# A change to a kernel

A Trainium2 kernel in raw Bass. Each change is traced through the code before it is run; then its result is given, and at the end why.

## The inputs

From the reference program:

~~~python
kernel_name = 'mk_decoder_preln_d2_seqx_r8_b347c3'
~~~

The reference program's inputs, by name, type and shape:

~~~text
x: float32 [16, 128, 256]
ctx_2048: float32 [16, 128, 256]
mask_BxS2_bk0: bool [16, 128]
L0_attn_w_qkv: float32 [768, 256]
L0_attn_b_qkv: float32 [768]
L0_attn_w_o: float32 [256, 256]
L0_attn_b_o: float32 [256]
L0_xattn_ssm_kernel: float32 [16, 256]
L0_xattn_D: float32 [16]
L0_ffn_router_w: float32 [8, 256]
L0_ffn_w1: float32 [8, 256, 256]
L0_ffn_v1: float32 [8, 256, 256]
L0_ffn_w2: float32 [8, 256, 256]
L0_ffn_shared_gate: float32 [256, 256]
L0_ffn_shared_up: float32 [256, 256]
L0_ffn_shared_down: float32 [256, 256]
L1_attn_Wq: float32 [256, 256]
L1_attn_bq: float32 [256]
L1_attn_Wk: float32 [256, 256]
L1_attn_bk: float32 [256]
L1_attn_Wv: float32 [256, 256]
L1_attn_bv: float32 [256]
L1_ffn_w1: float32 [1024, 256]
L1_ffn_b1: float32 [1024]
L1_ffn_ln_g: float32 [1024]
L1_ffn_ln_b: float32 [1024]
L1_ffn_w2: float32 [256, 1024]
L1_ffn_b2: float32 [256]
~~~

## The kernel

This version passes the check below. Parts that the changes do not touch are left out, as marked.

~~~python
from contextlib import ExitStack
import concourse.bass as bass
from concourse import mybir
from concourse.bass import ds
P = 128
NB = 16
D = 256
KT = D // P
NH = 16
HD = D // NH
GR = 4
GH = NH // GR
VW = 32
NE = 8
# ... lines 15 to 18 left out
INNER = 1024
# ... lines 20 to 22 left out
ATT_SCALE = float(HD) ** -0.5
# ... lines 24 to 30 left out
AX = mybir.AxisListType
def wait(eng, sem, value):
    if isinstance(value, int) and value <= 0:
        return
    eng.wait_ge(sem, value)
def there(t):
    return not isinstance(t, int) or 0 <= t < NB
# ... lines 38 to 48 left out
def upto(n):
    return min(n, NB) if isinstance(n, int) else n
class Stage:
    def __init__(self, tensor, scalar, vector, gpsimd, x_ready=None, sync=None, summed=None,
                 scattered=None, zeroed=None, pool_zero=None, sync_weights=None, weights=None,
                 beside=None, done=None, mask=None, follow=None, start=None):
# ... lines 55 to 58 left out
        self.beside, self.done, self.mask, self.follow = beside, done, mask, follow
        self.start = start
def build(nc, a, out, stages=6):
    ctx = ExitStack()
    with ctx:
        def sb(name, cols, dt=F32, rows=P):
            return ctx.enter_context(nc.sbuf_tensor(name, [rows, cols], dt))[:, :]
        def sem(name):
            return ctx.enter_context(nc.semaphore(name))
# ... lines 68 to 78 left out
        WORK = 6144
        work = sb("work", WORK)
        BESIDE = 4672
        beside_xn = work[:, BESIDE:BESIDE + 2 * D]
# ... lines 83 to 87 left out
        xnT = sb("xnT", 2 * D)
        qk_cols = sb("qk_cols", 2 * 6)
        of_head = sb("of_head", GH)
        powers = sb("powers", 7)
        tick = sb("tick", 1)
        ticks = sb("ticks", 4)
        tick_act = sb("tick_act", 1)
        tick_pool = sb("tick_pool", 2)
        ident = sb("ident", P)
        row_bias = sb("row_bias", 3 * D)
        rw = sb("rw", KT * NE)
        SMALL = 2048
        small = sb("small", SMALL)
        tri = sb("tri", P)
# ... lines 102 to 108 stand in the diff
        ctxT3 = kt_x(ctxT, NB * P)
        ctxR3 = kt_x(xn_all, NB * P)
        w_qkv3 = [kt_x(w, 3 * D) for w in w_qkv]
        w_o3 = kt_x(w_o, D)
        w_sh_gu = kt_x(w_sh[:, 0:KT * 2 * D], 2 * D)
        w_sh_d = kt_x(w_sh[:, KT * 2 * D:], D)
        w_ex_gu = kt_x(w_ex[:, 0:KT * NE * 2 * NI], NE * 2 * NI)
        w_ex_d = kt_x(w_ex[:, KT * NE * 2 * NI:], NE * D)
        rw3 = kt_x(rw, NE)
# ... lines 118 to 126 left out
        w_o_loaded = sem("w_o_loaded")
# ... lines 128 to 136 left out
        block = ctx.enter_context(nc.Block())
        front_sem = [{k: sem(f"front{n}_" + k) for k in (
            "bn_done", "stats", "eps_done", "rstd", "xn", "xnT_ps", "xnT")} for n in range(2)]
        class Front:
            def __init__(self, which, tiles_before, x_ready, own_x=False, copies_before=None, xn=xn):
                self.base = tiles_before
                self.base_T = tiles_before if copies_before is None else copies_before
# ... lines 144 to 149 left out
                self.xn, self.xnT_ps, self.xnT = sems["xn"], sems["xnT_ps"], sems["xnT"]
# ... lines 151 to 158 left out
        def front_stats(dve, f, t, u):
            f.x_ready(dve, t)
            if f.own_x:
                dve.memset(f.ticks[:, 0:1], 0.0)
            dve.bn_stats(slot2(f.bn_buf, u, 6), tile_of(x, t)).then_inc(f.bn_done, 1)
            dve.wait_ge(f.bn_done, f.base + t + 1)
            dve.memset(f.ticks[:, 1:2], 0.0)
            dve.bn_aggr(slot2(f.mv_buf, u, 2), slot2(f.bn_buf, u, 6)).then_inc(f.stats, 1)
# ... lines 167 to 173 left out
        def front_xn(dve, f, t, u, readers=()):
            dve.wait_ge(f.rstd, f.base + t + 1)
            if f.turned:
                wait(dve, f.xnT_ps, f.base + t - 1)
            for s, v in readers:
                wait(dve, s, v)
            dve.tensor_scalar(slot2(f.xn_buf, u, D), tile_of(x, t), f.mean[u], f.rstd_v[u],
                              ALU.subtract, ALU.mult).then_inc(f.xn, 1)
        def front_transpose(pe, f, t, u, bank):
            pe.wait_ge(f.xn, f.base + t + 1)
            wait(pe, f.xnT, f.base_T + t)
            for c in range(KT):
                mm = pe.transpose(bank[:, c * P:(c + 1) * P],
                                  f.xn_buf[:, u * D + c * P:u * D + (c + 1) * P], ident)
            mm.then_inc(f.xnT_ps, 1)
        def front_copy(act, f, t, u, bank, free, freed):
            act.wait_ge(f.xnT_ps, f.base + t + 1)
            wait(act, free, freed)
            act.copy(slot2(xnT, u, D), bank[:, 0:D]).then_inc(f.xnT, 1)
        att_sem = {k: sem("att_" + k) for k in (
            "qv_ps", "v_ps", "k_ps", "q_sb", "k_sb", "v_sb", "s_ps", "mx", "sub", "exp", "pT_ps", "pT",
            "pv", "oT", "ot_ps", "rsum", "att", "attT_ps", "attT", "o_ps", "x_bias", "x_new", "ones")}
        def attention(layer, x_ready, before, beside, follow):
            f = Front(0, 2 * NB * layer, x_ready, copies_before=3 * NB * layer)
            s = att_sem
            B = NB * layer
            o = 0
            prob = [work[:, r * 512:(r + 1) * 512] for r in range(GR)]
            o += GR * 512
            qT = [kt_x(work[:, o + u * D:o + (u + 1) * D], P) for u in range(2)]
            o += 2 * D
            va = [work[:, o + u * NH * VW:o + (u + 1) * NH * VW].rearrange("p (h w) -> p h w", w=VW)
                  for u in range(2)]
            o += 2 * NH * VW
            att = work[:, o:o + D]
            o += D
            attT = kt_x(work[:, o:o + D], P)
            o += D
            oT = work[:, o:o + 512]
            o += 512
            mxs = work[:, o:o + 4 * GR]
            rsum = work[:, o + 16:o + 32]
            assert o + 32 <= BESIDE
# ... lines 217 to 233 stand in the diff
                                      ident)
                mm.then_inc(s["pT_ps"], 1)
            def pe_pv(pe, t, u, r):
                pe.wait_ge(s["pT"], 4 * B + 4 * t + r + 1)
                if r == 0:
                    pe.wait_ge(s["v_sb"], B + t + 1)
                    wait(pe, s["oT"], B + t)
                for k in range(GH):
                    mm = pe.matmul(O[VW * k:VW * k + VW, r * P:(r + 1) * P], va[u][:, GH * r + k, :],
                                   probT[r % 2][:, k * P:(k + 1) * P], start=True, stop=True,
                                   skip_group_check=True)
                mm.then_inc(s["pv"], 1)
            def pe_o_turn(pe, t):
                pe.wait_ge(s["oT"], B + t + 1)
                wait(pe, s["att"], B + t)
                for r in range(GR):
                    mm = pe.transpose(OT[:, r * P:(r + 1) * P], oT[:, r * P:(r + 1) * P], ident)
                mm.then_inc(s["ot_ps"], 1)
            def pe_q(pe, t, u):
                xT = lambda c: xnT[:, u * D + c * P:u * D + (c + 1) * P]
                pe.wait_ge(f.xnT, f.base_T + t + 1)
                wait(pe, s["q_sb"], 2 * B + 2 * t)
                wait(pe, s["v_sb"], B + t)
                for j in range(2):
                    for c in range(KT):
                        mm = pe.matmul(QV[:, j * P:(j + 1) * P], w[:, c, j * P:(j + 1) * P], xT(c),
                                  start=(c == 0), stop=(c == KT - 1), skip_group_check=True)
                mm.then_inc(s["qv_ps"], 1)
            def pe_v(pe, t, u):
                xT = lambda c: xnT[:, u * D + c * P:u * D + (c + 1) * P]
                pe.wait_ge(s["q_sb"], 2 * B + 2 * (t + 1))
                for c in range(KT):
                    mm = pe.matmul(QV[:, D:2 * D], xT(c), w[:, c, 2 * D:3 * D], start=(c == 0),
                                   stop=(c == KT - 1), skip_group_check=True)
                mm.then_inc(s["v_ps"], 1)
            def pe_k(pe, t, u):
                xT = lambda c: xnT[:, u * D + c * P:u * D + (c + 1) * P]
                wait(pe, s["k_sb"], 2 * B + 2 * t)
                if layer == 0:
                    wait(pe, s["x_new"], B + t - 3)
                for j in range(2):
                    for c in range(KT):
                        mm = pe.matmul(KO[:, j * P:(j + 1) * P], w[:, c, D + j * P:D + (j + 1) * P],
                                       xT(c), start=(c == 0), stop=(c == KT - 1),
                                       skip_group_check=True)
                mm.then_inc(s["k_ps"], 1)
            def pe_att_turn(pe, t, xnT_before):
                pe.wait_ge(s["att"], B + t + 1)
                wait(pe, s["attT"], 2 * t)
                wait(pe, f.xnT, f.base_T + xnT_before)
                for c in range(KT):
                    mm = pe.transpose(X[:, D + c * P:D + (c + 1) * P], att[:, c * P:(c + 1) * P], ident)
                mm.then_inc(s["attT_ps"], 1)
            def pe_out(pe, t, keys_before):
                pe.wait_ge(s["attT"], 2 * (t + 1))
                wait(pe, s["x_new"], B + t)
                wait(pe, s["k_sb"], 2 * B + 2 * keys_before)
                for c in range(KT):
                    mm = pe.matmul(KO[:, D:2 * D], attT[:, c, :], w_o3[:, c, :], start=(c == 0),
                                   stop=(c == KT - 1), skip_group_check=True)
# ... lines 294 to 345 stand in the diff
                front_transpose(pe, f, 0, 0, X)
                pe.wait_ge(attn_loaded[layer], 16)
                pe_q(pe, 0, 0)
                pe_v(pe, 0, 0)
# ... lines 350 to 365 stand in the diff
            def act_v(act, t, u):
                act.wait_ge(s["v_ps"], B + t + 1)
                wait(act, s["pv"], 4 * B + 4 * (t - 1))
                act.copy(va[u][:, :, 0:HD], QV[:, D:2 * D].rearrange("p (h w) -> p h w", w=HD)
                         ).then_inc(s["v_sb"], 1)
            def act_oT(act, t):
                act.wait_ge(s["pv"], 4 * B + 4 * (t + 1))
                wait(act, s["ot_ps"], B + t)
                act.copy(oT, O).then_inc(s["oT"], 1)
            def act_attT(act, t):
                act.wait_ge(s["attT_ps"], t + 1)
                wait(act, s["o_ps"], t)
                for c in range(KT):
# ... lines 379 to 403 stand in the diff
                before(act)
                act.wait_ge(s["ones"], 2 * layer + 2)
                front_copy(act, f, 0, 0, X, s["v_ps"], B)
                act_q(act, 0, 0)
                act_v(act, 0, 0)
# ... lines 409 to 427 stand in the diff
                        KO[:, c * P:(c + 1) * P].unsqueeze(1).broadcast_to([P, GH, P]),
                        bias[:, 2 + c:3 + c], of_head.unsqueeze(2).broadcast_to([P, GH, P]),
                        ALU.add, ALU.mult).then_inc(s["k_sb"], 1)
            def dve_att(dve, t):
                dve.wait_ge(s["ot_ps"], B + t + 1)
                dve.reciprocal(rsum, O3[:, :, HD]).then_inc(s["rsum"], 1)
                dve.wait_ge(s["rsum"], B + t + 1)
                if layer == 0:
                    wait(dve, s["attT_ps"], t)
                else:
                    wait(dve, s["x_new"], B + t)
                dve.tensor_tensor(att.rearrange("p (h w) -> p h w", w=HD), O3[:, :, 0:HD],
                                  rsum.unsqueeze(2).broadcast_to([P, NH, HD]),
                                  ALU.mult).then_inc(s["att"], 1)
            def dve_x(dve, t):
                dve.wait_ge(s["x_bias"], B + t + 1)
                dve.wait_ge(s["o_ps"], t + 1)
                dve.tensor_tensor(tile_of(x, t), tile_of(x, t), KO[:, D:2 * D], ALU.add
                                  ).then_inc(s["x_new"], 1)
            def pool_x(pool, t):
                pool.wait_ge(s["x_bias"], B + t + 1)
                pool.wait_ge(s["att"], B + t + 1)
                pool.tensor_tensor(tick_pool[:, 0:1], powers[:, 0:1], powers[:, 1:2], ALU.add
                                   )
# ... lines 452 to 474 stand in the diff
                for u in range(2):
                    dve.memset(va[u], 1.0).then_inc(s["ones"], 1)
                for t in range(2):
                    front_stats(dve, f, t, t)
                    front_xn(dve, f, t, t)
                    beside("dve", dve, t - 2)
                dve_keys(dve, 0, 0)
                pipeline(dve, lambda t, u, i: dve_body(dve, t, u, i), ahead=2, behind=BEHIND, first=6,
                         beside=lambda t: beside("dve", dve, t))
            def pool_body(pool, t, u, i):
                if there(t + 2):
                    front_rstd(pool, f, t + 2, u)
                if there(t):
                    pool.wait_ge(f.xn, f.base + t + 1)
                    if isinstance(t, int) and t == 0:
                        pool.wait_ge(rows_loaded, 16)
                    pool.tensor_tensor(tile_of(x, t), tile_of(x, t),
                                       row_bias[:, layer * D:(layer + 1) * D],
                                       ALU.add).then_inc(s["x_bias"], 1)
                follow("pool", pool, t, u, 0)
                if layer == 1 and there(t - 1):
# ... lines 496 to 505 left out
        def convolution(x_ready, before):
# ... lines 507 to 509 left out
            kv = [kt_x(work[:, u * 2048:(u + 1) * 2048], 1024) for u in range(2)]
            toep = [kt_x(work[:, 4096 + u * 512:4096 + (u + 1) * 512], D) for u in range(2)]
            prod = [work[:, 5120 + u * 512:5120 + (u + 1) * 512] for u in range(2)]
            def beside(name, eng, t, u, step, X=None, KO=None, keys_read=None):
                n, m = t - 3, t - 4
                if name == "dve" and there(n):
                    if step == 1:
                        front_stats(eng, f, n, 1 - u)
                    if step == 3:
                        front_xn(eng, f, n, 1 - u)
                if name == "pool" and there(n):
                    front_rstd(eng, f, n, 1 - u)
                if name == "pe" and step == 0 and there(m):
                    front_transpose(eng, f, m, u, X)
                if name == "act" and step == 1 and there(m):
                    eng.wait_ge(f.xnT_ps, m + 1)
                    eng.copy(xnT_all3[:, :, ds(m * P, P)], kt_x(X[:, 0:D], P)).then_inc(f.xnT, 1)
                if name == "pe" and step == "X read":
                    wait(eng, f.xnT, upto(t - 3))
# ... lines 529 to 533 left out
            def sync(sp):
                before(sp)
                sp.wait_ge(f.xnT, NB)
# ... lines 537 to 544 left out
            def tensor(pe):
                before(pe)
                pe.wait_ge(f.xnT, NB)
                with pe.Fori(0, CH // 2) as i:
                    for u in range(2):
# ... lines 550 to 552 left out
                        for o in range(4):
                            lt, half = o // 2, o % 2
                            pe.wait_ge(s["prod"], 4 * h + o + 1)
                            for c in range(1 - lt, KT):
                                mm = pe.matmul(ps[4 * u + o], toep[u][:, c, lt * P:(lt + 1) * P],
# ... lines 558 to 562 left out
            def pool_kv(pool, h, u, guard):
                src = ctxR3.rearrange("p c (b n) -> p c b n", n=P)
                for c in range(KT):
                    chan = src[:, c, :, ds(h * CD, CD)]
                    pool.tensor_tensor(
                        kv[u][:, c, :].rearrange("p (b i j) -> p b i j", i=CD, j=CD),
                        chan.unsqueeze(3).broadcast_to([P, NB, CD, CD]),
                        chan.unsqueeze(2).broadcast_to([P, NB, CD, CD]),
# ... lines 571 to 581 left out
            def dve_prod(dve, h, u, o):
# ... lines 583 to 586 left out
                dve.tensor_tensor(prod[o % 2].rearrange("p (b i j) -> p b i j", i=CD, j=CD),
                                  ps[4 * u + o].rearrange("p (b i j) -> p b i j", i=CD, j=CD),
                                  q[:, :, ds(h * CD, CD)].unsqueeze(3).broadcast_to([P, NB // 2, CD, CD]),
                                  ALU.mult).then_inc(s["prod"], 1)
            def dve_sum(dve, h, o):
# ... lines 592 to 594 left out
                dve.tensor_reduce(dst[:, :, ds(h * CD, CD)],
                                  prod[o % 2].rearrange("p (b i j) -> p b j i", i=CD, j=CD),
                                  AX.X, ALU.add).then_inc(s["sum"], 1)
            def vector(dve):
                dve.wait_ge(f.xnT, f.base_T + NB)
# ... lines 600 to 609 left out
            return Stage(follow=beside, sync=sync, tensor=tensor, scalar=scalar, vector=vector,
                                   gpsimd=gpsimd, summed=s["sum"])
        def experts(conv_done, beside_slots):
# ... lines 613 to 622 left out
            xs = [work[:, u * D:(u + 1) * D] for u in range(2)]
            oT = xs
            xsT = [work[:, 512 + u * D:512 + (u + 1) * D] for u in range(2)]
            silu = [work[:, 1024 + u * D:1024 + (u + 1) * D] for u in range(2)]
            h = [work[:, 1536 + u * D:1536 + (u + 1) * D] for u in range(2)]
            hT = [work[:, 2048 + u * D:2048 + (u + 1) * D] for u in range(2)]
            y = [work[:, 2560 + u * D:2560 + (u + 1) * D] for u in range(2)]
            sh_silu = [work[:, 1024 + c * 512:1024 + (c + 1) * 512] for c in range(2)]
            sh_h = work[:, 2048:2048 + 4 * 1024]
# ... lines 632 to 640 left out
            mx, m2, gate_e, gate, posf = cut(16), cut(16), cut(16), cut(16), cut(16)
# ... lines 642 to 647 left out
            RANK, COUNT = ps[2][:, 0:P], ps[3][:, 0:NE]
            def act_oT(act, t, u):
                wait(act, s["o_ps"], t - 1)
                act.copy(kt_x(oT[u], P), outT3[:, :, ds(t * P, P)]).then_inc(s["oT"], 1)
            def act_route(act, t, u, i):
                if there(t + 1):
                    act_oT(act, t + 1, 1 - u)
                if there(t - 2):
                    act.wait_ge(f.xnT_ps, f.base + t - 1)
                    wait(act, s["lg_ps"], t - 3)
                    act.copy(slot2(xnT, u, D), ps[2][:, 0:D]).then_inc(f.xnT, 1)
                    act.copy(xnT_all3[:, :, ds((t - 2) * P, P)], kt_x(ps[2][:, 0:D], P)
                             ).then_inc(f.xnT, 1)
                    act.copy(tile_of(xn_all, t - 2), slot2(xn, u, D)).then_inc(s["kept"], 1)
                if there(t - 3):
                    act.wait_ge(s["lg_ps"], t - 2)
                    act.copy(lg[:, ds((t - 3) * NE, NE)], ps[3][:, 0:NE]).then_inc(s["lg"], 1)
            def pe_route(pe, t, u, i):
                if there(t):
                    pe.wait_ge(s["oT"], t + 1)
                    wait(pe, s["x_conv"], t - 1)
                    for c in range(KT):
                        mm = pe.transpose(ps[u][:, c * P:(c + 1) * P], oT[u][:, c * P:(c + 1) * P], ident)
                    mm.then_inc(s["o_ps"], 1)
                if there(t - 2):
                    pe.wait_ge(f.xn, f.base + t - 1)
                    wait(pe, f.xnT, f.base_T + 2 * (t - 2))
                    for c in range(KT):
                        mm = pe.transpose(ps[2][:, c * P:(c + 1) * P],
                                          xn[:, u * D + c * P:u * D + (c + 1) * P], ident)
                    mm.then_inc(f.xnT_ps, 1)
                if there(t - 3):
                    pe.wait_ge(f.xnT, f.base_T + 2 * (t - 2))
                    wait(pe, s["lg"], t - 3)
                    for c in range(KT):
                        mm = pe.matmul(ps[3][:, 0:NE], xnT[:, (1 - u) * D + c * P:(1 - u) * D + (c + 1) * P],
                                       rw3[:, c, :], start=(c == 0), stop=(c == KT - 1))
                    mm.then_inc(s["lg_ps"], 1)
            def dve_route(dve, t, u, i):
                if there(t):
                    dve.wait_ge(s["o_ps"], t + 1)
                    dve.tensor_tensor(tile_of(x, t), tile_of(x, t), ps[u][:, 0:D],
                                      ALU.add).then_inc(s["x_conv"], 1)
                    front_stats(dve, f, t, u)
                if there(t - 1):
                    front_xn(dve, f, t - 1, 1 - u, [(s["kept"], t - 2)])
# ... lines 694 to 696 left out
            def dve_positions(dve):
# ... lines 698 to 702 left out
                bc = lambda ap: ap.unsqueeze(2).broadcast_to([P, NB, NE])
                rows = lambda ap, k: ap.unsqueeze(1).broadcast_to([P, k, NE])
                dve.wait_ge(s["lg"], NB)
                step(dve.tensor_reduce(mx, te(lg), AX.X, ALU.max))
                step(dve.tensor_tensor(te(eq), te(lg), bc(mx), ALU.is_equal))
                step(dve.tensor_tensor(te(pr), te(eq), rows(prefer, NB), ALU.mult))
                step(dve.tensor_reduce(m2, te(pr), AX.X, ALU.max))
# ... lines 710 to 714 left out
                step(dve.tensor_tensor(te(slot_prod), rows(slots_of, NE), te(lower), ALU.mult))
                step(dve.tensor_reduce(first_slot, te(slot_prod), AX.X, ALU.add))
                step(dve.tensor_scalar(first_row, first_slot, float(P), None, ALU.mult))
                step(dve.tensor_tensor(te(val), te(RANK), rows(first_row, NB), ALU.add))
                step(dve.tensor_tensor(te(val), te(val), te(onehot), ALU.mult))
                step(dve.tensor_reduce(posf, te(val), AX.X, ALU.add))
                dve.tensor_copy(pos, posf).then_inc(s["pos"], 1)
                step(dve.tensor_tensor(te(cmp), slot_no.unsqueeze(2).broadcast_to([P, NS, NE]),
                                       rows(first_slot, NS), ALU.is_ge))
                step(dve.tensor_reduce(esum, te(cmp), AX.X, ALU.add))
# ... lines 725 to 742 left out
            def pe_piece(pe, n, p):
                c, k = p // 2, p % 2
                pe.wait_ge([s["sh_silu"], s["sh_h"]][k], 2 * n + c + 1)
                if p == 0:
                    pe.wait_ge(f.xnT, f.base_T + 8 * n + 8)
                for kt in range(KT):
                    mm = pe.matmul(ps[4 + p], w_sh_gu[:, kt, k * D + c * P:k * D + (c + 1) * P],
# ... lines 750 to 752 left out
            def act_piece(act, n, p):
                if p % 2 == 0:
# ... lines 755 to 757 left out
                    act.activation(sh_silu[c], ps[4 + p], ACT.Silu).then_inc(s["sh_silu"], 1)
            def dve_piece(dve, n, p):
                if p % 2 == 1:
# ... lines 761 to 763 left out
                    dve.tensor_tensor(sh_h[:, ds(n * 1024 + c * 512, 512)], sh_silu[c], ps[4 + p],
# ... lines 765 to 774 left out
            def pe_shared(pe, first, last):
                for t in range(first, last):
# ... lines 777 to 779 left out
                    for c in range(KT):
                        o = n * 1024 + c * 512 + j * P
                        mm = pe.matmul(ps[t % 2][:, 0:D], sh_h[:, o:o + P],
                                       w_sh_d[:, c, :], start=(c == 0), stop=(c == KT - 1))
                    mm.then_inc(s["sh_y"], 1)
            def dve_shared(dve, first, last):
                for t in range(first, last):
                    dve.wait_ge(s["sh_y"], t + 1)
                    dve.tensor_tensor(tile_of(x, t), tile_of(x, t), ps[t % 2][:, 0:D],
# ... lines 789 to 801 left out
            in_range = lambda t: not isinstance(t, int) or 0 <= t < NS
# ... lines 803 to 805 left out
            def pe_turn_slot(pe, t, u, i):
                pe.wait_ge(s[f"xs{u}"], 16 * (i + 1))
                wait(pe, s["xsT"], t)
                for c in range(KT):
                    mm = pe.transpose(ps[4][:, c * P:(c + 1) * P], xs[u][:, c * P:(c + 1) * P], ident)
                mm.then_inc(s["xsT_ps"], 1)
            def pe_slot(pe, t, u, i):
# ... lines 813 to 819 left out
                if in_range(t - 1):
                    pe.wait_ge(s["h"], t)
                    wait(pe, s["hT"], t - 1)
                    for c in range(KT):
                        mm = pe.transpose(ps[5][:, c * P:(c + 1) * P], h[1 - u][:, c * P:(c + 1) * P], ident)
                    mm.then_inc(s["hT_ps"], 1)
                if in_range(t):
# ... lines 827 to 829 left out
                    for k in range(2):
                        for c in range(KT):
                            mm = pe.matmul(ps[2 * k + u][:, 0:NI], xsT[u][:, c * P:(c + 1) * P],
# ... lines 833 to 835 left out
                if in_range(t - 1):
                    pe.wait_ge(s["hT"], t)
                    wait(pe, s["y"], t - 2)
                    for c in range(KT):
                        mm = pe.matmul(ps[6 + 1 - u][:, 0:D], hT[1 - u][:, c * P:(c + 1) * P],
# ... lines 841 to 843 left out
            def act_turn(act, t, u):
                act.wait_ge(s["xsT_ps"], t + 1)
                wait(act, s["gu"], t - 1)
                act.copy(xsT[u], ps[4][:, 0:D]).then_inc(s["xsT"], 1)
            def act_slot(act, t, u, i):
                if in_range(t + 1):
                    act_turn(act, t + 1, 1 - u)
                if in_range(t - 1):
                    act.wait_ge(s["hT_ps"], t)
                    wait(act, s["y_ps"], t - 2)
                    act.copy(hT[1 - u], ps[5][:, 0:D]).then_inc(s["hT"], 1)
                if in_range(t):
                    act.wait_ge(s["gu"], t + 1)
                    wait(act, s["h"], t - 1)
                    act.activation(silu[u], ps[u][:, 0:NI], ACT.Silu).then_inc(s["silu"], 1)
            def dve_slot(dve, t, u, i):
                if in_range(t):
                    dve.wait_ge(s["silu"], t + 1)
                    wait(dve, s["hT_ps"], t - 1)
                    dve.tensor_tensor(h[u], silu[u], ps[2 + u][:, 0:NI], ALU.mult).then_inc(s["h"], 1)
                if in_range(t - 1):
                    dve.wait_ge(s["y_ps"], t)
                    if not isinstance(t, int) or t - 3 >= 0:
                        dve.wait_ge(s[f"stored{1 - u}"], 16 * (i - 1 + u))
                    dve.tensor_copy(y[1 - u], ps[6 + 1 - u][:, 0:D]).then_inc(s["y"], 1)
# ... lines 869 to 872 left out
            def pool_zero(pool):
                pool.memset(zeros, 0.0).then_inc(s["zero"], 1)
                pool.wait_ge(s["zero"], 1)
                pool.dma_start(sorted_x.rearrange("(s p) d -> p s d", p=P),
                               zeros.unsqueeze(1).broadcast_to([P, NS, D])).then_inc(s["zeroed"], 16)
# ... lines 878 to 927 left out
            def scalar(act):
                act.wait_ge(conv_done, 66)
                act.copy(tick_act, powers[:, 1:2]).then_inc(s["sh_silu"], 2)
                act_oT(act, 0, 0)
# ... lines 932 to 935 left out
                act.activation(gate_e, mx, ACT.Exp, scale=-1.0).then_inc(s["gate_exp"], 1)
# ... lines 937 to 971 left out
        def memory_attention(x_ready):
            f = Front(1, NB, x_ready, own_x=True, xn=beside_xn)
            s = {k: sem(f"mem_{k}") for k in (
                "mask_loaded", "mask", "s_ps", "masked", "nmax", "exp", "pT_ps", "pT", "r_ps",
                "inv", "scale", "x_new")}
            mask32 = work[:, 3072:3584].bitcast(I32)
# ... lines 978 to 981 left out
            sc = [work[:, o + u * P:o + (u + 1) * P] for u in range(2)]
            prob = [work[:, o + (2 + u) * P:o + (3 + u) * P] for u in range(2)]
            probT = [work[:, o + (4 + u) * P:o + (5 + u) * P] for u in range(2)]
            o += 6 * P
            assert o <= WORK
            nmax, esum, inv, scale = ([mem_cols[:, 2 * k + u:2 * k + u + 1] for u in range(2)]
                                      for k in range(4))
            valid = mem_cols[:, 8:8 + NB]
            def sync(sp):
                sp.dma_start(mask32, a["mask"].broadcast_to([P, NB * P // 4])
                             ).then_inc(s["mask_loaded"], 16)
            def mask(dve, t):
# ... lines 994 to 996 left out
                if t == 1:
                    dve.tensor_reduce(valid, mask8.rearrange("p (b k) -> p b k", k=P), AX.X, ALU.max
                                      ).then_inc(s["mask"], 1)
            def on_pe(pe, t, u, step, X, KO, keys_read):
                m, p = t - 3, t - 4
                if step == 0:
                    if there(m):
                        front_transpose(pe, f, m, 1 - u, X)
                    if there(p):
                        pe.wait_ge(s["exp"], p + 1)
                        wait(pe, s["pT"], p)
                        pe.transpose(X[:, D:D + P], prob[u], ident).then_inc(s["pT_ps"], 1)
                if step == 1 and there(m):
                    pe.wait_ge(f.xnT, f.base_T + m + 1)
# ... lines 1011 to 1017 left out
                    mm.then_inc(s["s_ps"], 1)
                if step == 3 and there(p):
                    pe.wait_ge(s["pT"], p + 1)
                    keys_read(t + 2)
                    wait(pe, s["masked"], upto(t - 2))
# ... lines 1023 to 1025 left out
                if step == "X read":
                    wait(pe, f.xnT, f.base_T + upto(t - 2))
                    wait(pe, s["pT"], upto(t - 3))
                if step == "KO read":
                    wait(pe, s["x_new"], upto(t - 4))
            def on_act(act, t, u, step, X):
                m, p = t - 3, t - 4
                if step == 1:
                    if there(p):
                        act.wait_ge(s["pT_ps"], p + 1)
                    if there(m):
                        act.wait_ge(f.xnT_ps, f.base + m + 1)
                        wait(act, s["s_ps"], m - 1)
                        act.copy(slot2(xnT2, 1 - u, D), X[:, 0:D]).then_inc(f.xnT, 1)
# ... lines 1040 to 1042 left out
                if step == 3 and there(m):
                    act.wait_ge(s["nmax"], m + 1)
                    wait(act, s["pT_ps"], m - 1)
                    wait(act, s["inv"], m - 1)
                    act.activation(prob[1 - u], sc[1 - u], ACT.Exp, bias=nmax[1 - u],
                                   accum_out=esum[1 - u]).then_inc(s["exp"], 1)
            def on_dve(dve, t, u, step, KO):
                n, m, p, q = t - 2, t - 3, t - 4, t - 5
                if step == 0 and there(q):
                    dve.wait_ge(s["scale"], q + 1)
# ... lines 1053 to 1057 left out
                if step == 2 and there(m):
                    dve.wait_ge(s["s_ps"], m + 1)
                    wait(dve, s["exp"], m - 1)
# ... lines 1061 to 1067 left out
                if step == 3:
                    if there(p):
                        dve.wait_ge(s["exp"], p + 1)
                        wait(dve, s["scale"], p - 1)
# ... lines 1072 to 1074 left out
            def beside(name, eng, t, u, step, X=None, KO=None, keys_read=None):
# ... lines 1076 to 1083 left out
                if name == "pool" and there(t - 4):
# ... lines 1085 to 1088 left out
                    eng.tensor_tensor(scale[u], inv[u], valid[:, ds(t - 4, 1)], ALU.mult
                                      ).then_inc(s["scale"], 1)
            return Stage(None, None, None, None, sync=sync, mask=mask, follow=beside,
                         x_ready=lambda eng, t: wait(eng, s["x_new"], t + 1))
        def feed_forward(x_ready, before):
# ... lines 1094 to 1105 left out
            rows = xn_all[:, 0:3 * INNER]
# ... lines 1107 to 1114 left out
            qT = [work[:, 3072 + u * 512:3072 + (u + 1) * 512].bitcast(BF16) for u in range(2)]
# ... lines 1116 to 1122 left out
            def sync(sp):
                sp.wait_ge(s["w_done"], 2)
                sp.dma_start(rows, a["ffn_rows"].partition_broadcast(P)).then_inc(s["rows_loaded"], 16)
# ... lines 1126 to 1129 left out
            def act_weights(act, t):
# ... lines 1131 to 1135 left out
                if t in (3, "later"):
                    act.wait_ge(s["w_chain"], 2)
                    k = 0 if t == 3 else 1
                    act.activation(w32[k], w32[k], ACT.Identity, bias=c_magic,
                                   scale=wscale[:, k:k + 1]).then_inc(s["w_scaled"], 1)
            def pe_weights(pe, t):
                if t == 2:
# ... lines 1143 to 1145 left out
                    pe.matmul(ps[7][:, D:D + 2], ones, wabs, start=True, stop=True).then_inc(s["w_tot"], 1)
# ... lines 1147 to 1199 left out
            def pool_unscale(pool, t, u, k, read):
                wait(pool, *read)
# ... lines 1202 to 1211 left out
            def act_first(act, t, u, i):
                if there(t + 1):
                    act_squares(act, t + 1, 1 - u)
                if there(t - 2):
# ... lines 1216 to 1219 left out
                    for j in range(2):
                        act.activation(H[:, ds((t - 2) * INNER + j * 512, 512)], HB[u][j],
                                       ACT.Silu, scale=unscale[u]).then_inc(s["silu"], 1)
                if there(t):
                    act.wait_ge(s["qT_ps"], t + 1)
                    wait(act, s["h_ps"], 2 * (t - 1))
                    act.activation(qT[u][:, 0:D], TB[u][:, 0:D], ACT.Identity, bias=c_nmagic
                                   ).then_inc(s["qT"], 1)
            def pe_first(pe, t, u, i):
                if there(t):
                    pe.wait_ge(s["rounded"], t + 1)
                    wait(pe, s["qT"], t - 1)
# ... lines 1232 to 1235 left out
                if there(t - 1):
# ... lines 1237 to 1241 left out
                    pe.wait_ge(s["qT"], t)
# ... lines 1243 to 1288 left out
            def act_int(act, t, u, half):
                act.activation(qT[u][:, half * 512:(half + 1) * 512], TB2[u][half], ACT.Identity,
                               bias=c_nmagic).then_inc(s["qT"], 1)
            def act_second(act, t, u, i):
# ... lines 1293 to 1308 left out
                if there(t):
                    act.wait_ge(s["ln"], t + 1)
                    wait(act, s["eps"], NB + t - 1)
                    wait(act, s["var"], min(t + 2, NB) if isinstance(t, int) else t + 2)
# ... lines 1313 to 1315 left out
            def pe_second(pe, t, u, i):
                if there(t - 2):
                    pe.wait_ge(s["qT"], NB + 2 * (t - 1))
# ... lines 1319 to 1323 left out
                if there(t - 1):
                    pe.wait_ge(s["rounded"], NB + t)
                    wait(pe, s["qT"], NB + 2 * (t - 2))
# ... lines 1327 to 1439 left out
        def sync_loads(sp):
# ... lines 1441 to 1450 left out
            sp.dma_start(w_o3, cp(a["w_o"])).then_inc(w_o_loaded, 16)
# ... lines 1452 to 1460 left out
            sp.dma_start(kt_x(ctx_sb, D), v3(a["ctx"])).then_inc(ctx_loaded, 16)
# ... lines 1462 to 1482 left out
        nothing = lambda eng: None
        def first_stores(name, eng, t):
            work = {0: hank_load, 3: hank_add, 4: hank_store, 5: moe.pool_zero}
# ... lines 1486 to 1528 left out
        def _(act):
            act.wait_ge(tick_made, 1)
            act.activation(tick_act, tick_act, ACT.Exp).then_inc(tick_made, 1)
# ... lines 1532 to 1543 left out
def layouts(v):
# ... lines 1545 to 1547 left out
    ctx = f["ctx_2048"]
# ... lines 1549 to 1586 left out
~~~

## The check

Each version is built for the chip and then run in the instruction-level simulator with its race detector on. The run must end, and the outputs must be finite and agree with the reference within bounds. A version can fail by a data race, a semaphore race, a deadlock, NaN or inf, wrong values, a read of memory that it has not written, or a refusal by the build. The simulator fills memory that was never written with NaN and refuses most reads of bytes that still belong to an earlier tile.

## Change 1, to the kernel above

~~~diff
--- before.py
+++ after.py
@@ -102,7 +102,8 @@
         tri_bf = sb("tri_bf", P, BF16)
         ones_bf = sb("ones_bf", P, BF16)
         slot_iota = sb("slot_iota", NS + NE + NE * NE)
-        ps = [ctx.enter_context(nc.psum_tensor(f"ps{k}", [P, 512], F32))[:, :] for k in range(8)]
+        psum = ctx.enter_context(nc.psum_tensor("ps", [P, 8 * 512], F32))[:, :]
+        ps = [psum[:, k * 512:(k + 1) * 512] for k in range(8)]
         kt_x = lambda ap, n: ap.rearrange("p (c n) -> p c n", n=n)
         xnT_all3 = kt_x(xnT_all, NB * P)
         outT3 = kt_x(outT, NB * P)
@@ -217,17 +218,20 @@
             kTm = [kt_x(outT[:, u * 1024:(u + 1) * 1024], 512) for u in range(2)]
             probT = [outT[:, 2048 + r * 512:2048 + (r + 1) * 512] for r in range(2)]
             S, T, OT, O, X, QV, KO = ps[0:2], ps[2], ps[3], ps[4], ps[5], ps[6], ps[7]
+            S2 = psum[:, 0:1024].rearrange("p (h k) -> p h k", k=P)
+            prob2 = [work[:, g * 1024:(g + 1) * 1024] for g in range(2)]
             O3 = OT.rearrange("p (h w) -> p h w", w=VW)
             bias = qk_cols[:, 6 * layer:6 * layer + 6]
             BEHIND = 5
             w = w_qkv3[layer]
-            def pe_scores(pe, t, u, r):
-                wait(pe, s["sub"], 4 * B + 4 * t + r - 1)
-                c, rows = r // 2, slice(64 * (r % 2), 64 * (r % 2) + 64)
-                pe.matmul(S[r % 2], qT[u][rows, c, :], kTm[u][rows, c, :], start=True, stop=True
-                          ).then_inc(s["s_ps"], 1)
+            def pe_scores(pe, t, u, g):
+                wait(pe, s["sub"], 2 * B + 2 * t + g)
+                for k in range(2):
+                    rows = slice(64 * k, 64 * k + 64)
+                    mm = pe.matmul(S[k], qT[u][rows, g, :], kTm[u][rows, g, :], start=True, stop=True)
+                mm.then_inc(s["s_ps"], 1)
             def pe_turn(pe, t, u, r):
-                pe.wait_ge(s["exp"], 4 * B + 4 * t + r + 1)
+                pe.wait_ge(s["exp"], 2 * B + 2 * t + r // 2 + 1)
                 wait(pe, s["pT"], 4 * B + 4 * t + r)
                 for h in range(GH):
                     mm = pe.transpose(T[:, h * P:(h + 1) * P], prob[r][:, h * P:(h + 1) * P],
@@ -294,52 +298,54 @@
                 mm.then_inc(s["o_ps"], 1)
             def pe_body(pe, t, u, i):
                 keys_read = lambda n: wait(pe, s["k_sb"], 2 * B + 2 * upto(n))
-                for r in range(GR):
-                    if there(t):
-                        if r == 0:
-                            pe.wait_ge(s["q_sb"], 2 * B + 2 * (t + 1))
-                            pe.wait_ge(s["k_sb"], 2 * B + 2 * (t + 1))
-                        pe_scores(pe, t, u, r)
-                    if r == 3 and there(t + 2):
-                        if layer == 0:
-                            wait(pe, s["attT"], 2 * (t - 1))
-                        follow("pe", pe, t, u, "X read")
-                        front_transpose(pe, f, t + 2, u, X)
-                    if r < 2 and there(t - 1):
-                        pe_turn(pe, t - 1, 1 - u, r + 2)
-                        pe_pv(pe, t - 1, 1 - u, r + 1)
-                    if r == 2 and there(t + 1):
-                        pe_v(pe, t + 1, 1 - u)
-                    if r >= 2 and there(t):
-                        pe_turn(pe, t, u, r - 2)
-                    if r == 0:
-                        wait(pe, f.xnT, f.base_T + upto(t + 2))
-                        if layer == 0:
-                            wait(pe, s["attT"], 2 * upto(t - 2))
-                        follow("pe", pe, t, u, 0, X=X, KO=KO, keys_read=keys_read)
-                        if there(t + 1):
-                            pe_q(pe, t + 1, 1 - u)
-                    if r == 1:
-                        if there(t + 1):
-                            if layer == 1:
-                                follow("pe", pe, t, u, "KO read")
-                            pe_k(pe, t + 1, 1 - u)
-                        if layer == 0 and there(t - 2):
-                            follow("pe", pe, t, u, "X read")
-                            pe_att_turn(pe, t - 2, upto(t + 2))
-                        follow("pe", pe, t, u, 1, X=X, KO=KO, keys_read=keys_read)
-                    if r == 2 and there(t - 1):
-                        pe_pv(pe, t - 1, 1 - u, 3)
-                    if r == 3:
-                        if there(t - 1):
-                            pe_o_turn(pe, t - 1)
-                        if layer == 0 and there(t - 2):
-                            if isinstance(t, int) and t == 2:
-                                pe.wait_ge(w_o_loaded, 16)
-                            pe_out(pe, t - 2, upto(t + 2))
-                        if there(t):
-                            pe_pv(pe, t, u, 0)
-                        follow("pe", pe, t, u, 3, X=X, KO=KO, keys_read=keys_read)
+                if there(t):
+                    pe.wait_ge(s["q_sb"], 2 * B + 2 * (t + 1))
+                    pe.wait_ge(s["k_sb"], 2 * B + 2 * (t + 1))
+                    pe_scores(pe, t, u, 0)
+                if there(t + 1):
+                    pe_q(pe, t + 1, 1 - u)
+                if there(t - 1):
+                    pe_turn(pe, t - 1, 1 - u, 2)
+                    pe_pv(pe, t - 1, 1 - u, 1)
+                wait(pe, f.xnT, f.base_T + upto(t + 2))
+                if layer == 0:
+                    wait(pe, s["attT"], 2 * upto(t - 2))
+                follow("pe", pe, t, u, 0, X=X, KO=KO, keys_read=keys_read)
+                if there(t - 1):
+                    pe_turn(pe, t - 1, 1 - u, 3)
+                    pe_pv(pe, t - 1, 1 - u, 2)
+                if there(t + 1):
+                    if layer == 1:
+                        follow("pe", pe, t, u, "KO read")
+                    pe_k(pe, t + 1, 1 - u)
+                if layer == 0 and there(t - 2):
+                    follow("pe", pe, t, u, "X read")
+                    pe_att_turn(pe, t - 2, upto(t + 2))
+                follow("pe", pe, t, u, 1, X=X, KO=KO, keys_read=keys_read)
+                if there(t):
+                    pe_scores(pe, t, u, 1)
+                if there(t + 1):
+                    pe_v(pe, t + 1, 1 - u)
+                if there(t - 1):
+                    pe_pv(pe, t - 1, 1 - u, 3)
+                if there(t):
+                    pe_turn(pe, t, u, 0)
+                if there(t + 2):
+                    if layer == 0:
+                        wait(pe, s["attT"], 2 * (t - 1))
+                    follow("pe", pe, t, u, "X read")
+                    front_transpose(pe, f, t + 2, u, X)
+                if layer == 0 and there(t - 2):
+                    if isinstance(t, int) and t == 2:
+                        pe.wait_ge(w_o_loaded, 16)
+                    pe_out(pe, t - 2, upto(t + 2))
+                if there(t):
+                    pe_turn(pe, t, u, 1)
+                if there(t - 1):
+                    pe_o_turn(pe, t - 1)
+                if there(t):
+                    pe_pv(pe, t, u, 0)
+                follow("pe", pe, t, u, 3, X=X, KO=KO, keys_read=keys_read)
             def tensor(pe):
                 pe.wait_ge(const_loaded, 16 * N_CONST)
                 before(pe)
@@ -350,16 +356,16 @@
                 pe_k(pe, 0, 0)
                 front_transpose(pe, f, 1, 1, X)
                 pipeline(pe, lambda t, u, i: pe_body(pe, t, u, i), ahead=2, behind=BEHIND, first=6)
-            def act_exp(act, t, r):
-                act.wait_ge(s["sub"], 4 * B + 4 * t + r + 1)
-                act.activation(prob[r], prob[r], ACT.Exp, scale=ATT_SCALE).then_inc(s["exp"], 1)
+            def act_exp(act, t, g):
+                act.wait_ge(s["sub"], 2 * B + 2 * t + g + 1)
+                act.activation(prob2[g], prob2[g], ACT.Exp, scale=ATT_SCALE).then_inc(s["exp"], 1)
             def act_copy(act, t, r):
                 act.wait_ge(s["pT_ps"], 4 * B + 4 * t + r + 1)
                 wait(act, s["pv"], 4 * B + 4 * t + r - 1)
                 act.copy(probT[r % 2], T).then_inc(s["pT"], 1)
             def act_q(act, t, u):
                 act.wait_ge(s["qv_ps"], B + t + 1)
-                wait(act, s["s_ps"], 4 * B + 4 * (t - 1))
+                wait(act, s["s_ps"], 2 * B + 2 * (t - 1))
                 for c in range(KT):
                     act.activation(qT[u][:, c, :], QV[:, c * P:(c + 1) * P], ACT.Identity,
                                    bias=bias[:, c:c + 1]).then_inc(s["q_sb"], 1)
@@ -379,25 +385,28 @@
                     act.activation(attT[:, c, :], X[:, D + c * P:D + (c + 1) * P], ACT.Identity,
                                    bias=bias[:, 4 + c:5 + c]).then_inc(s["attT"], 1)
             def act_body(act, t, u, i):
-                for r in range(GR):
-                    if r == 1:
-                        follow("act", act, t, u, 1, X=X)
-                    if r == 2 and layer == 0 and there(t - 2):
-                        act_attT(act, t - 2)
-                    if there(t):
-                        act_exp(act, t, r)
-                    if r < 2 and there(t - 1):
-                        act_copy(act, t - 1, r + 2)
-                    if r >= 2 and there(t):
-                        act_copy(act, t, r - 2)
-                    if r == 1 and there(t + 1):
-                        act_q(act, t + 1, 1 - u)
-                    if r == 2 and there(t - 1):
-                        act_oT(act, t - 1)
-                    if r == 2 and there(t + 1):
-                        act_v(act, t + 1, 1 - u)
-                    if r == 3 and there(t + 2):
-                        front_copy(act, f, t + 2, u, X, s["v_ps"], B + t + 1)
+                if there(t + 1):
+                    act_q(act, t + 1, 1 - u)
+                if there(t - 1):
+                    act_copy(act, t - 1, 2)
+                follow("act", act, t, u, 1, X=X)
+                if there(t - 1):
+                    act_copy(act, t - 1, 3)
+                if there(t):
+                    act_exp(act, t, 0)
+                if layer == 0 and there(t - 2):
+                    act_attT(act, t - 2)
+                if there(t + 1):
+                    act_v(act, t + 1, 1 - u)
+                if there(t - 1):
+                    act_oT(act, t - 1)
+                if there(t):
+                    act_copy(act, t, 0)
+                if there(t + 2):
+                    front_copy(act, f, t + 2, u, X, s["v_ps"], B + t + 1)
+                if there(t):
+                    act_exp(act, t, 1)
+                    act_copy(act, t, 1)
                 follow("act", act, t, u, 3, X=X)
             def scalar(act):
                 act.wait_ge(const_loaded, 16 * N_CONST)
@@ -409,19 +418,18 @@
                 front_copy(act, f, 1, 1, X, s["v_ps"], B)
                 pipeline(act, lambda t, u, i: act_body(act, t, u, i), ahead=2, behind=BEHIND, first=6,
                          beside=lambda t: beside("act", act, t))
-            def dve_softmax(dve, t, r):
-                bank = S[r % 2].rearrange("p (h k) -> p h k", k=P)
-                m = mxs[:, 4 * r:4 * r + 4]
-                dve.wait_ge(s["s_ps"], 4 * B + 4 * t + r + 1)
-                dve.tensor_reduce(m, bank, AX.X, ALU.max).then_inc(s["mx"], 1)
-                dve.wait_ge(s["mx"], 4 * B + 4 * t + r + 1)
-                wait(dve, s["pT_ps"], 4 * B + 4 * (t - 1) + r + 1)
-                dve.tensor_tensor(prob[r].rearrange("p (h k) -> p h k", k=P), bank,
-                                  m.unsqueeze(2).broadcast_to([P, GH, P]),
+            def dve_softmax(dve, t, g):
+                m = mxs[:, 8 * g:8 * g + 8]
+                dve.wait_ge(s["s_ps"], 2 * B + 2 * t + g + 1)
+                dve.tensor_reduce(m, S2, AX.X, ALU.max).then_inc(s["mx"], 1)
+                dve.wait_ge(s["mx"], 2 * B + 2 * t + g + 1)
+                wait(dve, s["pT_ps"], 4 * B + 4 * (t - 1) + 2 * g + 2)
+                dve.tensor_tensor(prob2[g].rearrange("p (h k) -> p h k", k=P), S2,
+                                  m.unsqueeze(2).broadcast_to([P, 2 * GH, P]),
                                   ALU.subtract).then_inc(s["sub"], 1)
             def dve_keys(dve, t, u):
                 dve.wait_ge(s["k_ps"], B + t + 1)
-                wait(dve, s["s_ps"], 4 * B + 4 * (t - 1))
+                wait(dve, s["s_ps"], 2 * B + 2 * (t - 1))
                 for c in range(KT):
                     dve.scalar_tensor_tensor(
                         kTm[u][:, c, :].rearrange("p (e k) -> p e k", k=P),
@@ -452,23 +460,25 @@
                 pool.tensor_tensor(tile_of(x, t), tile_of(x, t), att, ALU.add
                                    ).then_inc(s["x_new"], 1)
             def dve_body(dve, t, u, i):
-                for r in range(GR):
-                    if there(t):
-                        dve_softmax(dve, t, r)
-                    if r == 0:
-                        if layer == 0 and there(t - 3):
-                            dve_x(dve, t - 3)
-                        if there(t + 2):
-                            front_stats(dve, f, t + 2, u)
-                    if r == 1 and there(t + 2):
-                        front_xn(dve, f, t + 2, u)
-                    follow("dve", dve, t, u, r, KO=KO)
-                    if r == 2:
-                        if there(t + 1):
-                            dve_keys(dve, t + 1, 1 - u)
-                        follow("dve", dve, t, u, "2 end", KO=KO)
-                    if r == 3 and there(t - 1):
-                        dve_att(dve, t - 1)
+                if there(t):
+                    dve_softmax(dve, t, 0)
+                if layer == 0 and there(t - 3):
+                    dve_x(dve, t - 3)
+                if there(t + 2):
+                    front_stats(dve, f, t + 2, u)
+                follow("dve", dve, t, u, 0, KO=KO)
+                if there(t + 1):
+                    dve_keys(dve, t + 1, 1 - u)
+                if there(t + 2):
+                    front_xn(dve, f, t + 2, u)
+                follow("dve", dve, t, u, 1, KO=KO)
+                if there(t):
+                    dve_softmax(dve, t, 1)
+                follow("dve", dve, t, u, 2, KO=KO)
+                follow("dve", dve, t, u, "2 end", KO=KO)
+                if there(t - 1):
+                    dve_att(dve, t - 1)
+                follow("dve", dve, t, u, 3, KO=KO)
             def vector(dve):
                 dve.wait_ge(const_loaded, 16 * N_CONST)
                 before(dve)
~~~

### Trace

1. The diff, in order.
- PSUM: eight tensors `ps{k}` become one `[P, 8*512]` F32 tensor, with `ps[k]` as 2 KiB slices.
- `S2` spans banks 0 and 1 as 8x128; `prob2[g]` spans `work[g*1024:(g+1)*1024]`.
- `pe_scores` takes g in 0..1, two matmuls, one `s_ps` increment. `pe_turn` waits on `exp` by pairs.
- `pe_body` is flattened and reordered: q early, k, then follow step 1, then scores 1, v.
- `act_exp` and `act_q` have new counts; `act_body` is reordered.
- `dve_softmax` covers 8 heads, `m = mxs[:, 8*g:8*g+8]`; `dve_keys` has a new count.
- `dve_body`: `dve_keys(t+1)` moves ahead of `front_xn`, follow steps 1 and 2 and the second softmax; `dve_att` moves ahead of follow step 3.

2. PSUM layout. 4096 fp32 is 16 KiB per partition, the whole of PSUM, as eight 2 KiB tensors were. Each matmul still writes one bank: `S[k]` is 512 columns inside bank k. `S2` is read by VectorE only; the Trainium skill's advanced details page states that trn2 can read several banks in one instruction. The subtract has one PSUM tensor input and `m` in SBUF. Legal.

3. Head mapping. Old r=2g+k used `c = r // 2`, rows 64*(r%2), bank r%2 and `prob[r]`. New g,k uses column block g, rows 64k, bank k, and lands at `prob2[g][k*512:]`, which is `prob[2g+k]`. g=1,k=1 gives work[1536:2048] = `prob[3]`. Values match. The two row tiles target different banks, so they do not meet in one bank; matmuls complete in order, so one increment on the last covers both. `mxs` ends at 16, where `rsum` starts.

4. Counts, B=0. scores(0,0): `sub` 0. scores(0,1): `sub`>=1, so softmax(0,0) has left both banks. Middle, t=5: scores(5,0) waits `sub`>=10, softmax(4,1) done; scores(5,1) waits 11. t=15: 30 and 31. Layer 1 adds 2B=32, equal to layer 0's total. softmax(t,0) overwrites `prob2[0]` after `pT_ps` >= 4(t-1)+2, i.e. turns (t-1,0),(t-1,1). softmax(t,1) needs 4t, reached by turn(t-1,3), before scores(t,1) on PE. `act_q(t+1)` waits `s_ps`>=2t, both scores of t-1, whose `qT` slot it reuses; `dve_keys` likewise. The write of `m` follows `s_ps` 2t+1, which itself waits for sub(t-1,1), so the old `m` has been read.

5. Can layer 0 deadlock? At t=5 PE: scores(5,0), q(6) (needs act_v(5), ACT body 4), turn(4,2) (exp(4,1) and copy(4,1), both ACT body 4), pv(4,1). turn(4,3) needs copy(4,2), which is second in ACT body 5 behind act_q(6), already fed. k(6) needs `x_new`>=3 from dve_x(2), just behind softmax(5,0). scores(5,1) needs only `sub`. v(6), pv(4,3) with copy(4,3), turn(5,0) with exp(5,0). ACT's v(6) waits `pv`>=20, pv(4,3), whose inputs precede it. out(3) needs keys(6), free after k(6). o_turn(4) needs act_oT(4), before which only fed work stands. No cycle. The ends, t=15 and t=16, drop t+1 and t+2 work and the same feeds remain.

6. Layer 0 banks. X: the convolution transpose waits `f.xnT` upto(t+2) and `attT` 2(t-2); `pe_att_turn` follows "X read"; the t+2 transpose waits `attT` 2(t-1). KO: k(t+1) waits `x_new` t-2; `pe_out` waits `k_sb` for keys(t+1). QV: q waits `v_sb`, v waits `q_sb`. T: `pT`. O: pv(t,0) waits `oT` t. OT: o_turn waits `att`. These hold.

7. Layer 1, where follow is the memory attention. Which bank does its step-1 score matmul (`s_ps`, lines 1011 to 1017 left out) write? `on_pe` is handed only X and KO. `on_dve` is handed only KO, and under `step == 2` waits `s_ps` and produces `masked`. PE step 3 waits `masked` next to `keys_read(t + 2)`, while "X read" never waits on `masked`. The printed lines therefore place the scores in KO, bank 7.

8. Does anything order DVE's read of KO in `dve_keys(t+1)` against that matmul? PE issues `pe_k(t+1)`, then follow step 1. In the passing code, DVE reached keys(t+1) at r==2, after softmax(t,2), which waited for a score matmul issued after step 1, and after follow 2, which waited for `s_ps` m+1. So the read always came after the step-1 write. Could step 1 hold a hidden `keys_read(t+2)`? In the passing code that would stop PE at r=1 for keys(t+1), while DVE stood at softmax(t,2) needing PE's r=2 scores: a deadlock. The passing code ran, so no such wait sits in those lines.

9. The new order by hand, layer 1, t=5, u=1. PE: k(6) into KO[:, 0:256], `k_ps` reaches B+7. PE: step 1, m=2, waits `f.xnT` base_T+3, met by ACT's follow 1, which stands right after copy(4,2). The score matmul writes KO. DVE after softmax(5,0) and follow 0: `dve.wait_ge(s["k_ps"], B + t + 1)` with t=6, met by k(6), then two `scalar_tensor_tensor` reads of KO over all partitions. Neither waits for the other: `k_sb` 2B+14 is awaited only at PE step 3, and `s_ps` 3 only at DVE follow 2, now later. PE write and VectorE read share bank 7 and every quadrant. The Trainium skill's PSUM page says such overlap is `PSUM_COLLISION`, even at disjoint columns. This begins at t=3 (m=0) and recurs through t=14.

10. The mirrored case: can pe_k(t+2) meet the masked read, now that `k_sb` no longer implies it? In body 4, step 0 before pe_k waits memory `exp`>=1, and that exp waits `nmax` 1, made from masked scores. For later bodies `exp` p+1 and "KO read" cover it.

11. `dve_att` ahead of follow 3: `ot_ps` B+t comes from o_turn before PE's step 3, and `x_new` B+t-1 from Pool's body t-1. The scale in Pool follow needs DVE follow 3 of the same body, which follows att(t-1) without depending on pool_x(t-1). No cycle.

12. Weighing. Pair arithmetic, mapping and layer 0 hold. The fault found is the unordered access to KO between the memory score matmul and `dve_keys`, lost with the move of keys ahead of follow 2 and the later softmax. It rests on placing the scores in KO, inferred from waits because the matmul lines are left out. The forecast is a PSUM bank race in layer 1, with a pass the alternative if the scores lie elsewhere.

Verdict before the run: it fails with a data race (chance of passing: 24 in 100).

### Result

The version failed with a data race.

~~~text
PsumBankConflict: PSUM bank conflict (core 0): DVE READ(ps) and the earlier PE WRITE(ps) both use PSUM bank 7, partitions 0-31, and nothing orders them: the earlier instruction is PE instruction #1623 and engine DVE is only synchronized with PE instructions through #1621.
Prior Instruction I-7485 :  PE Matmult out=[dt.float32@ps_set+3840:[[4096, 128], [1, 128]]] in=[dt.float32@ctxT_set+2048:[[4096, 128], [1, 128]], dt.float32@xn_all_set+3712:[[4096, 128], [1, 128]]] start_tensor_calc=False stop_tensor_calc=True tile_size=(128, 128) tile_position=(0, 0)  update:S[mem_s_ps]++1
Current Instruction I-4109 : DVE TensorScalarPtr wait:S[att_s_ps]>=38 out=[dt.float32@wide_set+12288:[[16384, 128], [1, 512]]] in=[dt.float32@ps_set+3584:[[4096, 128], [0, 4], [1, 128]], dt.float32@qk_cols_set+8:[[12, 128], [1, 1]], dt.float32@of_head_set:[[4, 128], [1, 4], [0, 128]]] op0=AluOpType.add reverse0=False op1=AluOpType.mult reverse1=False apply_transpose=False is_tensor_scalar_addr=False is_scalar_tensor_tensor=True is_tensor_tensor_scan=False negate_second_output=False  update:S[att_k_sb]++1
~~~

## Trying a fix

Step 9 found this fault: `dve_keys` for tile 4 (`att_s_ps` at least 38, layer 1, body 3) reads bank 7 from column 0, while PE #1623 writes memory scores at column 256. PE must await `k_sb` before follow step 1; `dve_keys` stays early.

~~~diff
--- before.py
+++ after.py
@@ -322,4 +322,6 @@
                     follow("pe", pe, t, u, "X read")
                     pe_att_turn(pe, t - 2, upto(t + 2))
+                if layer == 1:
+                    keys_read(t + 2)
                 follow("pe", pe, t, u, 1, X=X, KO=KO, keys_read=keys_read)
                 if there(t):
~~~

`keys_read(t + 2)` holds the score matmul until both reads by `dve_keys(t + 1)` are done. No cycle appears: those reads need `k_ps` from the preceding `pe_k`, old scores, softmax(t, 0) and DVE follow step 0, none of which needs PE step 1. Past the last tile `upto` caps the count. The risk is a second ordering fault in the memory attention, whose waits are partly left out; the printed feeds speak for a pass. Chance of passing: 82 in 100.

The patched version passed the check.

The run confirms that the wait orders the reads before the score matmul, with no cycle or further report; the patched version was not run on a chip. It cures the fault. It gives up the overlap of `dve_keys` with step 1 and PE work behind it in layer 1. "PE must await `k_sb`" is too strong: DVE could instead wait for the memory `s_ps` before `dve_keys` in the bodies where step 1 writes scores. The waits of step 1 in lines 1011 to 1017 are left out.

## Why change 1 failed

The rule that decides goes by bank and quadrant, in the message and in the Trainium skill's PSUM page, so disjoint columns do not excuse the overlap. Before the change, a later softmax and follow step 2 ahead of `dve_keys` implied that the matmul was finished. By that page an overlap on trn2 raises `PSUM_COLLISION` and readers mostly get wrong data, so a run on a chip would be harmed whenever the two coincide (not run).

The trace in hindsight. The forecast was right, and steps 8 and 9 decided it. Step 7 placed the scores in KO by inference, since the matmul's lines are left out; the output offset 3840 settles that. Step 8's exclusion of a hidden `keys_read(t + 2)` agrees with the result. Step 10 leans on unseen lines for `nmax`, and step 11 for the inputs of the Pool scale. The patched version keeps the DVE order that both speak of, with the masked read after `dve_keys` and `dve_att` ahead of follow step 3, and ran without a report there. The trace named no second fault, and the run of the patched version showed none.

To carry over. When an engine's access to a shared PSUM bank is moved in its queue, list every other engine's access, read or write, to any column of that bank in the same quadrants, and check that each is still ordered against the moved access, by a wait on one side or the other, including waits that earlier neighbours supplied.
